# A change to a kernel

A Trainium2 kernel in raw Bass. Each change is traced through the code before it is run; then its result is given, and at the end why.

## The inputs

From the reference program:

~~~python
kernel_name = 'mk_xattn_ffn_d1_seqx_r4_502e00'
~~~

The reference program's inputs, by name, type and shape:

~~~text
x: float32 [2, 1024, 256]
ctx_1024: float32 [2, 154, 256]
mask_BxSxS2_bk0: bool [2, 1024, 154]
L0_xattn_W_attn: float32 [256, 512]
L0_ffn_gate_w: float32 [8, 256]
L0_ffn_w1: float32 [8, 256, 256]
L0_ffn_b1: float32 [8, 256]
L0_ffn_w2: float32 [8, 256, 256]
L0_ffn_b2: float32 [8, 256]
L0_ffn_w3: float32 [8, 256, 256]
L0_ffn_b3: float32 [8, 256]
L0_ffn_sw1: float32 [512, 256]
L0_ffn_sw2: float32 [512, 256]
L0_ffn_sw3: float32 [256, 512]
~~~

## The kernel

This version passes the check below.

~~~python
import numpy as np
import concourse.bass as bass
from concourse import mybir
from contextlib import ExitStack
F32 = mybir.dt.float32
BF16 = mybir.dt.bfloat16
I32 = mybir.dt.int32
U8 = mybir.dt.uint8
U32 = mybir.dt.uint32
ALU = mybir.AluOpType
ACT = mybir.ActivationFunctionType
AX = mybir.AxisListType
B, S, KEYS, D = 2, 1024, 154, 256
H, E, TOP, I = 256, 8, 2, 512
P = 128
KD = D // P
TILES = B * S // P
G = 4
GROUPS = TILES // G
GT = G * P
IC = I // P
SLOTS = TOP * TILES + E - 1
U = 3
assert SLOTS % U == 0
XR = 8
GR = 4
EPS = 1e-5
FAR = -1e30
ORDER = [("qk", 0), ("pt", 0), ("pv", 0), ("ht", 0)]
ORDER += [("qk", 1), ("s", 0, 0), ("pt", 1), ("s", 0, 1), ("pv", 1), ("s", 0, 2), ("ht", 1)]
ORDER += [("qk", 2), ("s", 0, 3), ("pt", 2), ("zo", 0), ("pv", 2), ("s", 1, 0), ("ht", 2)]
ORDER += [("qk", 3), ("s", 1, 1), ("pt", 3), ("s", 1, 2), ("pv", 3), ("s", 1, 3), ("ht", 3)]
ORDER += [("choose",), ("zo", 1), ("place",)]
ORDER += [("xs", 0), ("s", 2, 0), ("xs", 1), ("s", 2, 1), ("xs", 2), ("s", 2, 2), ("xs", 3), ("s", 2, 3)]
ORDER += [("xs", 4), ("zo", 2), ("xs", 5), ("xs", 6), ("xs", 7)]
ORDER += [("s", 3, 0), ("s", 3, 1), ("s", 3, 2), ("s", 3, 3), ("zo", 3)]
def build(nc, x_in, xt_in, ctx_in, mask_in, wa_in, wb_in, gate_in, w13_in, b13_in, w2_in, b2_in,
          sw1_in, sw2_in, sw3_in, out, xs_dram, ys_dram):
    stack = ExitStack()
    with stack:
        def sb(name, shape, dt=F32):
            return stack.enter_context(nc.sbuf_tensor(name, shape, dt))
        def ps(name, shape, dt=F32):
            return stack.enter_context(nc.psum_tensor(name, shape, dt))
        def sem(name):
            return stack.enter_context(nc.semaphore(name))
        ident = sb("ident", [P, P])
        before = sb("before", [P, P], BF16)
        ones = sb("ones", [P, P], BF16)
        expert8 = sb("expert8", [P, E])
        slot_no = sb("slot_no", [1, SLOTS])
        half = sb("half", [P, G])
        zeros = sb("zeros", [P, D])
        w13 = sb("w13", [P, E, KD, 2 * H])
        w2 = sb("w2", [P, E, KD, D])
        sw1 = sb("sw1", [P, KD, I])
        sw2 = sb("sw2", [P, KD, I])
        sw3 = sb("sw3", [P, IC, D])
        b13 = sb("b13", [P, E, 2 * H])
        b2 = sb("b2", [P, E, D])
        gate = sb("gate", [P, KD, E])
        waT = sb("waT", [P, KD, D])
        wb = sb("wb", [P, KD, D])
        wbT = sb("wbT", [P, KD, D])
        def views(name, sizes, arena=None):
            n = sum(int(np.prod(shape)) for shape in sizes.values())
            arena = arena if arena is not None else sb(name, [P, n])
            found, at = {}, 0
            for key, shape in sizes.items():
                size = int(np.prod(shape))
                ap = arena[:, at:at + size]
                if len(shape) > 1:
                    names = "abcd"[:len(shape)]
                    ap = ap.rearrange(f"p ({' '.join(names)}) -> p {' '.join(names)}", **dict(zip(names, shape)))
                found[key] = ap
                at += size
            return arena, found
        arena, early = views("arena", {
            "ctx": (B, 2, D), "ctxc": (B, 2, D), "ctxT": (B, KD, 2 * P), "ctxcT": (B, KD, 2 * P), "ew": (B, 2, D),
            "xT": (KD, 2, GT), "masked": (G, KEYS), "expd": (G, KEYS), "prob": (G, 2 * P), "probT": (2, GT)})
        _, late = views("arena", {
            "xs": (XR, D), "xin": (U, D), "xinT": (U, KD, P), "u13": (U, 2 * H), "h1": (U, H), "h1T": (U, KD, P),
            "x2": (U, D), "y": (U, D), "yg": (GR, TOP, D)}, arena)
        ctx, ctxc, ctxT, ctxcT, ew = (early[k] for k in ("ctx", "ctxc", "ctxT", "ctxcT", "ew"))
        xT, masked, expd, prob, probT = (early[k] for k in ("xT", "masked", "expd", "prob", "probT"))
        xs, xin, xinT, u13, h1, h1T, x2, y, yg = late.values()
        x = sb("x", [P, TILES, D])
        mask = sb("mask", [P, TILES, KEYS], U8)
        h = sb("h", [P, TILES, D])
        hT = sb("hT", [P, GROUPS, KD, GT])
        bstat = sb("bstat", [P, 6])
        wstat = sb("wstat", [P, 6, 6])
        wmean = sb("wmean", [P, 6, 2])
        stat = sb("stat", [P, G, 6])
        mean = sb("mean", [P, 2, G, 2])
        vare = sb("vare", [P, 2, G])
        rstd = sb("rstd", [P, 2, G])
        top = sb("top", [P, G])
        nbias = sb("nbias", [P, G])
        total = sb("total", [P, G])
        scaled = sb("scaled", [P, G])
        rinv = sb("rinv", [P, G])
        gated = sb("gated", [P, 2, GT])
        hz = sb("hz", [P, IC, GT])
        logit = sb("logit", [P, TILES, E])
        best = sb("best", [P, TOP, TILES])
        equal = sb("equal", [P, TILES, E])
        number = sb("number", [P, TILES])
        chosen = sb("chosen", [P, TOP, TILES, E])
        rest = sb("rest", [P, TILES, E])
        expl = sb("expl", [P, TILES, E])
        part = sb("part", [P, TILES, E])
        weight = sb("weight", [P, TOP, TILES])
        lsum = sb("lsum", [P, TILES])
        either = sb("either", [P, TILES + 1, E], BF16)
        count = sb("count", [P, E], I32)
        ntile = sb("ntile", [P, E], I32)
        cum = sb("cum", [P, 4, E // 2 + E])
        base = sb("base", [P, E])
        spot = sb("spot", [P, TILES, E])
        place = sb("place", [P, TOP, TILES])
        place_i = sb("place_i", [P, TOP, TILES], U32)
        ended = sb("ended", [1, SLOTS, E])
        owner_f = sb("owner_f", [1, SLOTS])
        owner = sb("owner", [1, SLOTS], I32)
        pA = ps("pA", [P, G, D])
        pT = ps("pT", [P, 2, 512])
        pZ = ps("pZ", [P, 2, 512])
        pO = ps("pO", [P, G, D])
        pU = [pA[:, 0:2, :].rearrange("p a b -> p (a b)"), pA[:, 2:4, :].rearrange("p a b -> p (a b)"), pT[:, 0, :]]
        pXT = pT[:, 1, 0:KD * P]
        pHT = pZ[:, 0, 0:KD * P]
        p2 = [pZ[:, 1, 0:D], pO[:, 0, :], pO[:, 2, :]]
        s_const = sem("s_const")
        s_sel = sem("s_sel")
        s_x = [sem(f"s_xload{g}") for g in range(GROUPS)]
        s_xT = [sem(f"s_xT{g}") for g in range(2)]
        s_ctx = sem("s_ctx")
        s_ctx0 = sem("s_ctx0")
        s_wa = sem("s_wa")
        s_mask = sem("s_mask")
        s_gate = sem("s_gate")
        s_sw = sem("s_sw")
        s_we = sem("s_we")
        s_fill = sem("s_fill")
        s_center = sem("s_center")
        s_prepT = sem("s_prepT")
        s_prepE = sem("s_prepE")
        s_ewT = sem("s_ewT")
        s_ew = sem("s_ew")
        s_var = sem("s_var")
        s_eps = sem("s_eps")
        s_rstd = sem("s_rstd")
        s_qk = sem("s_qk")
        s_masked = sem("s_masked")
        s_nbias = sem("s_nbias")
        s_exp = sem("s_exp")
        s_prob = sem("s_prob")
        s_pt = sem("s_pt")
        s_ptA = sem("s_ptA")
        s_ptD = sem("s_ptD")
        s_pv = sem("s_pv")
        s_x1 = sem("s_x1")
        s_h = sem("s_h")
        s_ht = sem("s_ht")
        s_hTa = sem("s_hTa")
        s_hTd = sem("s_hTd")
        s_lg = sem("s_lg")
        s_logit = sem("s_logit")
        s_z1 = sem("s_z1")
        s_z2 = sem("s_z2")
        s_gated = sem("s_gated")
        s_hz = sem("s_hz")
        s_zo = sem("s_zo")
        s_zadd = sem("s_zadd")
        s_lmax = sem("s_lmax")
        s_expl = sem("s_expl")
        s_either = sem("s_either")
        s_rank = sem("s_rank")
        s_owner = sem("s_owner")
        s_xs = sem("s_xs")
        s_scat = [sem(f"s_scat{i}") for i in range(XR)]
        s_xin = [sem(f"s_xin{i}") for i in range(U)]
        s_xinP = sem("s_xinP")
        s_xinT = sem("s_xinT")
        s_u = sem("s_u")
        s_u13 = sem("s_u13")
        s_h1 = sem("s_h1")
        s_h1P = sem("s_h1P")
        s_h1T = sem("s_h1T")
        s_p2 = sem("s_p2")
        s_x2 = sem("s_x2")
        s_y = sem("s_y")
        s_yout = [sem(f"s_yout{i}") for i in range(U)]
        s_yg = [sem(f"s_yg{i}") for i in range(GR)]
        s_sum = sem("s_sum")
        s_out = sem("s_out")
        s_dve = sem("s_dve")
        xT_v = xt_in.rearrange("(k p) n -> p k n", p=P)
        x_v = x_in.rearrange("(t p) d -> p t d", p=P)
        xs_v = xs_dram.rearrange("(j p) d -> j p d", p=P)
        ys_v = ys_dram.rearrange("(j p) d -> j p d", p=P)
        out_v = out.rearrange("(t p) d -> t p d", p=P)
        LAST = SLOTS // U - 1
        def need(engine, semaphore, value):
            if not isinstance(value, int) or value > 0:
                engine.wait_ge(semaphore, value)
        def over_tiles(engine, tile):
            for n in range(2):
                for s in range(U):
                    tile(n * U + s, s, n)
            with engine.Fori(2, LAST) as n:
                for s in range(U):
                    tile(n * U + s, s, n)
            for s in range(U):
                tile(LAST * U + s, s, LAST)
        def is_first(j, lag):
            return isinstance(j, int) and j < lag
        def is_last(j, lead):
            return isinstance(j, int) and j + lead >= SLOTS
        block = stack.enter_context(nc.Block())
        @block.sync
        def _(sp):
            def load_group(g):
                if g >= 2:
                    sp.wait_ge(s_pv, g - 1)
                sp.dma_start(xT[:, :, g % 2, :], xT_v[:, :, g * GT:(g + 1) * GT]).then_inc(s_xT[g % 2], 16)
                sp.dma_start(x[:, g * G:(g + 1) * G, :], x_v[:, g * G:(g + 1) * G, :]).then_inc(s_x[g], 16)
            sp.wait_ge(s_ctx0, 1)
            sp.dma_start(ctx[:, :, 0, :], ctx_in[:, 0:P, :].rearrange("b p d -> p b d")).then_inc(s_ctx, 16)
            sp.dma_start(ctx[0:KEYS - P, :, 1, :], ctx_in[:, P:KEYS, :].rearrange("b p d -> p b d")).then_inc(s_ctx, 16)
            load_group(0)
            sp.dma_start(mask[:], mask_in).then_inc(s_mask, 16)
            sp.dma_start(gate[:], gate_in).then_inc(s_gate, 16)
            load_group(1)
            sp.dma_start(sw1[:], sw1_in).then_inc(s_sw, 16)
            sp.dma_start(sw2[:], sw2_in).then_inc(s_sw, 16)
            sp.dma_start(sw3[:], sw3_in).then_inc(s_sw, 16)
            load_group(2)
            load_group(3)
            sp.wait_ge(s_const, 1)
            sp.dma_start(xs_dram.rearrange("(j p) d -> p j d", p=P),
                         zeros[:].rearrange("p (o d) -> p o d", o=1).to_broadcast([P, SLOTS, D])).then_inc(s_fill, 16)
            sp.dma_start(w13[:], w13_in).then_inc(s_we, 16)
            sp.dma_start(w2[:], w2_in).then_inc(s_we, 16)
            sp.dma_start(b13[:], b13_in.to_broadcast([P, E, 2 * H])).then_inc(s_we, 16)
            sp.dma_start(b2[:], b2_in.to_broadcast([P, E, D])).then_inc(s_we, 16)
            for i in range(XR):
                sp.wait_ge(s_scat[i], 16 * (TOP * TILES // XR))
            def load(j, s):
                sp.dma_start(xin[:, s, :], xs_v[j]).then_inc(s_xin[s], 16)
            def store(j, s):
                sp.wait_ge(s_y, j + 1)
                sp.dma_start(ys_v[j], y[:, s, :]).then_inc(s_yout[s], 16)
            for j in range(U):
                load(j, j)
            def tile(j, s, n):
                if not is_last(j, U):
                    sp.wait_ge(s_xinP, j + 1)
                    load(j + U, s)
                if not is_first(j, 2):
                    store(j - 2, (s + 1) % U)
            over_tiles(sp, tile)
            store(SLOTS - 2, U - 2)
            store(SLOTS - 1, U - 1)
            for t in range(TILES):
                sp.wait_ge(s_sum, t + 1)
                sp.dma_start(out_v[t], x[:, t, :]).then_inc(s_out, 16)
            sp.wait_ge(s_out, 16 * TILES)
        @block.gpsimd
        def _(pool):
            nc.gpsimd.memset(ctx[:], 0.0).then_inc(s_ctx0, 1)
            nc.gpsimd.memset(ident[:], 0.0).then_inc(s_sel, 1)
            nc.gpsimd.memset(ones[:], 1.0).then_inc(s_sel, 1)
            nc.gpsimd.memset(half[:], -0.5).then_inc(s_sel, 1)
            nc.gpsimd.memset(prob[:], 0.0).then_inc(s_sel, 1)
            nc.gpsimd.memset(either[:], 0.0).then_inc(s_sel, 1)
            nc.gpsimd.memset(cum[:], 0.0).then_inc(s_sel, 1)
            nc.gpsimd.iota(expert8[:], pattern=[[1, E]], base=-E, channel_multiplier=0,
                           allow_small_or_imprecise_dtypes=True).then_inc(s_sel, 1)
            nc.gpsimd.iota(slot_no[:], pattern=[[1, SLOTS]], base=0, channel_multiplier=0,
                           allow_small_or_imprecise_dtypes=True).then_inc(s_sel, 1)
            pool.wait_ge(s_sel, 8)
            nc.gpsimd.affine_select(out=ident[:], in_=ident[:], compare_op=ALU.not_equal, fill=1.0, base=0,
                                    pattern=[[-1, P]], channel_multiplier=1).then_inc(s_sel, 1)
            nc.gpsimd.affine_select(out=before[:], in_=ones[:], compare_op=ALU.is_gt, fill=0.0, base=0,
                                    pattern=[[1, P]], channel_multiplier=-1).then_inc(s_sel, 1)
            nc.gpsimd.memset(zeros[:], 0.0).then_inc(s_const, 1)
            for stage in ORDER:
                if stage[0] in ("qk", "pv"):
                    n = 2 * stage[1] + (stage[0] == "pv")
                    if n == 0:
                        pool.wait_ge(s_sel, 10)
                    pool.wait_ge(s_var, n + 1)
                    nc.gpsimd.tensor_tensor(rstd[:, n % 2, :], vare[:, n % 2, :], half[:], ALU.pow).then_inc(s_rstd, 1)
            pool.wait_ge(s_fill, 16)
            for n in range(TOP * TILES):
                t, k = n // TOP, n % TOP
                pool.wait_ge(s_xs, n + 1)
                nc.gpsimd.indirect_dma_start(
                    out=xs_dram, out_offset=bass.IndirectOffsetOnAxis(ap=place_i[:, k, t:t + 1], axis=0),
                    in_=xs[:, n % XR, :], in_offset=None).then_inc(s_scat[n % XR], 16)
            for s in range(U):
                pool.wait_ge(s_yout[s], 16 * (SLOTS // U))
            for t in range(TILES):
                if t >= GR:
                    pool.wait_ge(s_sum, t - GR + 1)
                for k in range(TOP):
                    nc.gpsimd.indirect_dma_start(
                        out=yg[:, t % GR, k, :], out_offset=None, in_=ys_dram,
                        in_offset=bass.IndirectOffsetOnAxis(ap=place_i[:, k, t:t + 1], axis=0)
                    ).then_inc(s_yg[t % GR], 16)
        @block.scalar
        def _(act):
            act.dma_start(waT[:], wa_in).then_inc(s_wa, 16)
            act.dma_start(wb[:], wb_in).then_inc(s_wa, 16)
            for n, (dst, bank) in enumerate([(ctxT[:, 0], 0), (ctxT[:, 1], 1), (ctxcT[:, 0], 0), (ctxcT[:, 1], 1), (wbT[:], 0)]):
                act.wait_ge(s_prepT, n + 1)
                nc.scalar.activation(dst.rearrange("p k n -> p (k n)"), pT[:, bank, :], ACT.Copy).then_inc(s_prepE, 1)
            for b in range(B):
                act.wait_ge(s_ewT, b + 1)
                nc.scalar.activation(ew[:, b].rearrange("p k n -> p (k n)"), pZ[:, b, :], ACT.Copy).then_inc(s_ew, 1)
            n_s = 0
            for stage in ORDER:
                name, g = stage[0], stage[1] if len(stage) > 1 else None
                if name == "qk":
                    act.wait_ge(s_nbias, g + 1)
                    if g:
                        act.wait_ge(s_prob, g)
                    for i in range(G):
                        nc.scalar.activation(expd[:, i, :], masked[:, i, :], ACT.Exp, bias=nbias[:, i:i + 1],
                                             scale=rstd[:, 0, i:i + 1], accum_out=total[:, i:i + 1]).then_inc(s_exp, 1)
                if name == "pt":
                    act.wait_ge(s_pt, g + 1)
                    if g:
                        act.wait_ge(s_pv, g)
                    nc.scalar.activation(probT[:, 0, :], pT[:, 0, :], ACT.Copy).then_inc(s_ptA, 1)
                if name == "ht":
                    act.wait_ge(s_ht, g + 1)
                    nc.scalar.activation(hT[:, g, 0, :], pT[:, 0, :], ACT.Copy).then_inc(s_hTa, 1)
                if name == "s":
                    act.wait_ge(s_z1, n_s + 1)
                    if n_s >= 2:
                        act.wait_ge(s_hz, n_s - 1)
                    nc.scalar.activation(gated[:, n_s % 2, :], pZ[:, 0, :], ACT.Silu).then_inc(s_gated, 1)
                    n_s += 1
                if name == "choose":
                    act.wait_ge(s_lmax, 1)
                    nc.scalar.activation(expl[:], part[:], ACT.Exp).then_inc(s_expl, 1)
            def xin_copy(j, s):
                act.wait_ge(s_xinP, j + 1)
                nc.scalar.activation(xinT[:, s].rearrange("p k n -> p (k n)"), pXT, ACT.Copy).then_inc(s_xinT, 1)
            xin_copy(0, 0)
            xin_copy(1, 1)
            def tile(j, s, n):
                if not is_last(j, 2):
                    xin_copy(j + 2, (s + 2) % U)
                act.wait_ge(s_u13, j + 1)
                nc.scalar.activation(h1[:, s, :], u13[:, s, 0:H], ACT.Silu).then_inc(s_h1, 1)
            over_tiles(act, tile)
        @block.tensor
        def _(pe):
            pe.wait_ge(s_sel, 10)
            pe.wait_ge(s_ctx, 32)
            def turn(dst, src):
                return nc.tensor.transpose(dst, src, ident[:])
            for n, (src, bank) in enumerate([(ctx[:, 0], 0), (ctx[:, 1], 1), (ctxc[:, 0], 0), (ctxc[:, 1], 1), (wb, 0)]):
                if n >= 2:
                    pe.wait_ge(s_prepE, n - 1)
                    pe.wait_ge(s_center, min(n - 1, 3))
                for k in range(KD):
                    for c in range(2):
                        last = turn(pT[:, bank, (2 * k + c) * P:(2 * k + c + 1) * P], src[:, c, k * P:(k + 1) * P])
                last.then_inc(s_prepT, 1)
            pe.wait_ge(s_wa, 32)
            for b in range(B):
                for c in range(2):
                    for k in range(KD):
                        last = nc.tensor.matmul(pZ[:, b, c * D:(c + 1) * D], ctxT[:, b, k, c * P:(c + 1) * P], waT[:, k, :],
                                                start=(k == 0), stop=(k == KD - 1))
                last.then_inc(s_ewT, 1)
            pe.wait_ge(s_prepE, 5)
            pe.wait_ge(s_ew, 2)
            n_s = n_z = 0
            for stage in ORDER:
                name, g = stage[0], stage[1] if len(stage) > 1 else None
                b = g // (GROUPS // B) if g is not None else None
                if name == "qk":
                    pe.wait_ge(s_xT[g % 2], 16 * (g // 2 + 1))
                    if g:
                        pe.wait_ge(s_x1, g)
                    for i in range(G):
                        for k in range(KD):
                            last = nc.tensor.matmul(pA[:, i, 0:KEYS], xT[:, k, g % 2, i * P:(i + 1) * P],
                                                    ctxcT[:, b, k, 0:KEYS], start=(k == 0), stop=(k == KD - 1))
                    last.then_inc(s_qk, 1)
                if name == "pt":
                    pe.wait_ge(s_prob, g + 1)
                    if g:
                        pe.wait_ge(s_logit, g)
                    for c in range(2):
                        for i in range(G):
                            last = turn(pT[:, c, i * P:(i + 1) * P], prob[:, i, c * P:(c + 1) * P])
                    last.then_inc(s_pt, 1)
                if name == "pv":
                    pe.wait_ge(s_ptA, g + 1)
                    pe.wait_ge(s_ptD, g + 1)
                    for i in range(G):
                        cols = slice(i * P, (i + 1) * P)
                        for k in range(KD):
                            nc.tensor.matmul(pA[:, i, :], xT[:, k, g % 2, cols], wbT[:, k, :], start=(k == 0), stop=False)
                        for c in range(2):
                            last = nc.tensor.matmul(pA[:, i, :], probT[:, c, cols], ew[:, b, c, :], start=False, stop=(c == 1))
                    last.then_inc(s_pv, 1)
                if name == "ht":
                    pe.wait_ge(s_h, g + 1)
                    for k in range(KD):
                        for i in range(G):
                            last = turn(pT[:, k, i * P:(i + 1) * P], h[:, g * G + i, k * P:(k + 1) * P])
                    last.then_inc(s_ht, 1)
                    pe.wait_ge(s_hTa, g + 1)
                    pe.wait_ge(s_hTd, g + 1)
                    if g == 0:
                        pe.wait_ge(s_gate, 16)
                    for i in range(G):
                        for k in range(KD):
                            last = nc.tensor.matmul(pT[:, 0, i * E:(i + 1) * E], hT[:, g, k, i * P:(i + 1) * P], gate[:, k, :],
                                                    start=(k == 0), stop=(k == KD - 1))
                    last.then_inc(s_lg, 1)
                if name == "s":
                    c = stage[2]
                    if n_s == 0:
                        pe.wait_ge(s_sw, 48)
                    else:
                        pe.wait_ge(s_gated, n_s)
                    for k in range(KD):
                        last = nc.tensor.matmul(pZ[:, 0, :], sw1[:, k, c * P:(c + 1) * P], hT[:, g, k, :],
                                                start=(k == 0), stop=(k == KD - 1))
                    last.then_inc(s_z1, 1)
                    if n_s:
                        pe.wait_ge(s_hz, n_s)
                    for k in range(KD):
                        last = nc.tensor.matmul(pZ[:, 1, :], sw2[:, k, c * P:(c + 1) * P], hT[:, g, k, :],
                                                start=(k == 0), stop=(k == KD - 1))
                    last.then_inc(s_z2, 1)
                    n_s += 1
                if name == "zo":
                    pe.wait_ge(s_hz, n_s)
                    if n_z:
                        pe.wait_ge(s_zadd, n_z)
                    for i in range(G):
                        for c in range(IC):
                            last = nc.tensor.matmul(pO[:, i, :], hz[:, c, i * P:(i + 1) * P], sw3[:, c, :],
                                                    start=(c == 0), stop=(c == IC - 1))
                    last.then_inc(s_zo, 1)
                    n_z += 1
                if name == "place":
                    pe.wait_ge(s_either, 1)
                    cols = (TILES + 1) * E
                    nc.tensor.matmul(pT[:, 0, 0:cols], before[:], either[:].rearrange("p t e -> p (t e)"), start=True, stop=False)
                    for d in range(1, TILES + 1):
                        last = nc.tensor.matmul(pT[:, 0, d * E:cols], ones[:],
                                                either[:, 0:TILES + 1 - d, :].rearrange("p t e -> p (t e)"),
                                                start=False, stop=(d == TILES))
                    last.then_inc(s_rank, 1)
            pe.wait_ge(s_we, 64)
            pe.wait_ge(s_owner, 1)
            pe.wait_ge(s_zadd, GROUPS)
            def owner_of(j):
                return pe.value_load(owner[0:1, bass.ds(j, 1)], min_val=0, max_val=E - 1)
            def turn_in(j, s, n):
                pe.wait_ge(s_xin[s], 16 * (n + 1))
                need(pe, s_xinT, j)
                for k in range(KD):
                    last = turn(pXT[:, k * P:(k + 1) * P], xin[:, s, k * P:(k + 1) * P])
                last.then_inc(s_xinP, 1)
            def inner(j, s):
                e = owner_of(j)
                pe.wait_ge(s_xinT, j + 1)
                need(pe, s_u13, j + 1 - U)
                for k in range(KD):
                    last = nc.tensor.matmul(pU[s], xinT[:, s, k, :], w13[:, bass.ds(e, 1), k, :], start=(k == 0), stop=(k == KD - 1))
                last.then_inc(s_u, 1)
            def turn_h1(j, s):
                pe.wait_ge(s_h1, j + 1)
                need(pe, s_h1T, j)
                for k in range(KD):
                    last = turn(pHT[:, k * P:(k + 1) * P], h1[:, s, k * P:(k + 1) * P])
                last.then_inc(s_h1P, 1)
            def outer(j, s):
                e = owner_of(j)
                pe.wait_ge(s_h1T, j + 1)
                need(pe, s_x2, j + 1 - U)
                for k in range(KD):
                    last = nc.tensor.matmul(p2[s], h1T[:, s, k, :], w2[:, bass.ds(e, 1), k, :], start=(k == 0), stop=(k == KD - 1))
                last.then_inc(s_p2, 1)
            turn_in(0, 0, 0)
            turn_in(1, 1, 0)
            def tile(j, s, n):
                inner(j, s)
                if not is_first(j, 1):
                    turn_h1(j - 1, (s + 2) % U)
                if not is_last(j, 2):
                    turn_in(j + 2, (s + 2) % U, n + (s + 2) // U)
                if not is_first(j, 2):
                    outer(j - 2, (s + 1) % U)
            over_tiles(pe, tile)
            turn_h1(SLOTS - 1, U - 1)
            outer(SLOTS - 2, U - 2)
            outer(SLOTS - 1, U - 1)
        @block.vector
        def _(dve):
            chain = [0]
            def link(ins):
                chain[0] += 1
                ins.then_inc(s_dve, 1)
                dve.wait_ge(s_dve, chain[0])
            V = nc.vector
            dve.wait_ge(s_ctx, 32)
            for n in range(4):
                link(V.bn_stats(wstat[:, n, :], ctx[:, n // 2, n % 2, :]))
            for n in range(4):
                link(V.bn_aggr(wmean[:, n, :], wstat[:, n, :]))
            for n in range(4):
                ins = V.tensor_scalar(ctxc[:, n // 2, n % 2, :], ctx[:, n // 2, n % 2, :], wmean[:, n, 0:1], None, ALU.subtract)
                if n % 2:
                    ins.then_inc(s_center, 1)
            dve.wait_ge(s_wa, 32)
            for n in range(KD):
                link(V.bn_stats(wstat[:, 4 + n, :], wb[:, n, :]))
            for n in range(KD):
                link(V.bn_aggr(wmean[:, 4 + n, :], wstat[:, 4 + n, :]))
            for n in range(KD):
                ins = V.tensor_scalar(wb[:, n, :], wb[:, n, :], wmean[:, 4 + n, 0:1], None, ALU.subtract)
            ins.then_inc(s_center, 1)
            dve.wait_ge(s_sel, 10)
            def variances(g, which):
                for i in range(G):
                    ins = V.bn_stats(stat[:, i, :], x[:, g * G + i, :])
                link(ins)
                for i in range(G):
                    ins = V.bn_aggr(mean[:, which, i, :], stat[:, i, :])
                link(ins)
                V.tensor_scalar(vare[:, which, :], mean[:, which, :, 1], EPS, None, ALU.add).then_inc(s_var, 1)
            n_s = n_z = n_x = 0
            for stage in ORDER:
                name, g = stage[0], stage[1] if len(stage) > 1 else None
                if name == "qk":
                    dve.wait_ge(s_x[g], 16)
                    variances(g, 0)
                    dve.wait_ge(s_qk, g + 1)
                    if g == 0:
                        dve.wait_ge(s_mask, 16)
                    else:
                        dve.wait_ge(s_exp, G * g)
                    link(V.scalar_tensor_tensor(masked[:], mask[:, g * G:(g + 1) * G, :], FAR, pA[:, :, 0:KEYS], ALU.mult, ALU.add))
                    link(V.tensor_reduce(top[:], masked[:], AX.X, ALU.max))
                    dve.wait_ge(s_rstd, 2 * g + 1)
                    V.scalar_tensor_tensor(nbias[:], top[:], -1.0, rstd[:, 0, :], ALU.mult, ALU.mult).then_inc(s_nbias, 1)
                    dve.wait_ge(s_exp, G * (g + 1))
                    link(V.tensor_tensor(scaled[:], total[:], rstd[:, 0, :], ALU.mult))
                    link(V.reciprocal(rinv[:], scaled[:]))
                    if g:
                        dve.wait_ge(s_pt, g)
                    for i in range(G):
                        ins = V.tensor_scalar(prob[:, i, 0:KEYS], expd[:, i, :], rinv[:, i:i + 1], None, ALU.mult)
                    ins.then_inc(s_prob, 1)
                if name == "pt":
                    dve.wait_ge(s_pt, g + 1)
                    if g:
                        dve.wait_ge(s_pv, g)
                    V.tensor_copy(probT[:, 1, :], pT[:, 1, :]).then_inc(s_ptD, 1)
                if name == "pv":
                    dve.wait_ge(s_pv, g + 1)
                    for i in range(G):
                        t = g * G + i
                        ins = V.scalar_tensor_tensor(x[:, t, :], pA[:, i, :], rstd[:, 0, i:i + 1], x[:, t, :], ALU.mult, ALU.add)
                    ins.then_inc(s_x1, 1)
                    dve.wait_ge(s_x1, g + 1)
                    variances(g, 1)
                    dve.wait_ge(s_rstd, 2 * g + 2)
                    for i in range(G):
                        t = g * G + i
                        ins = V.tensor_scalar(h[:, t, :], x[:, t, :], mean[:, 1, i, 0:1], rstd[:, 1, i:i + 1], ALU.subtract, ALU.mult)
                    ins.then_inc(s_h, 1)
                if name == "ht":
                    dve.wait_ge(s_ht, g + 1)
                    V.tensor_copy(hT[:, g, 1, :], pT[:, 1, :]).then_inc(s_hTd, 1)
                    dve.wait_ge(s_lg, g + 1)
                    V.tensor_copy(logit[:, g * G:(g + 1) * G, :].rearrange("p t e -> p (t e)"), pT[:, 0, 0:G * E]).then_inc(s_logit, 1)
                if name == "s":
                    c = stage[2]
                    dve.wait_ge(s_z2, n_s + 1)
                    dve.wait_ge(s_gated, n_s + 1)
                    if c == 0 and n_z:
                        dve.wait_ge(s_zo, n_z)
                    V.tensor_tensor(hz[:, c, :], gated[:, n_s % 2, :], pZ[:, 1, :], ALU.mult).then_inc(s_hz, 1)
                    n_s += 1
                if name == "zo":
                    dve.wait_ge(s_zo, n_z + 1)
                    for i in range(0, G, 2):
                        t = g * G + i
                        ins = V.tensor_tensor(x[:, t:t + 2, :], pO[:, i:i + 2, :], x[:, t:t + 2, :], ALU.add)
                    ins.then_inc(s_zadd, 1)
                    n_z += 1
                if name == "choose":
                    def spread(ap):
                        return ap.rearrange("p (t o) -> p t o", o=1).to_broadcast([P, TILES, E])
                    numbers = expert8[:].rearrange("p (o e) -> p o e", o=1).to_broadcast([P, TILES, E])
                    def pick(k, src):
                        link(V.tensor_reduce(best[:, k, :], src, AX.X, ALU.max))
                        link(V.tensor_tensor(equal[:], src, spread(best[:, k, :]), ALU.is_equal))
                        link(V.tensor_tensor(equal[:], equal[:], numbers, ALU.mult))
                        link(V.tensor_reduce(number[:], equal[:], AX.X, ALU.min))
                        link(V.tensor_tensor(chosen[:, k], numbers, spread(number[:]), ALU.is_equal))
                    dve.wait_ge(s_logit, GROUPS)
                    pick(0, logit[:])
                    link(V.scalar_tensor_tensor(rest[:], chosen[:, 0], FAR, logit[:], ALU.mult, ALU.add))
                    pick(1, rest[:])
                    V.tensor_tensor(either[:, 0:TILES, :], chosen[:, 0], chosen[:, 1], ALU.add).then_inc(s_either, 1)
                    V.tensor_tensor(part[:], logit[:], spread(best[:, 0, :]), ALU.subtract).then_inc(s_lmax, 1)
                    dve.wait_ge(s_expl, 1)
                    link(V.tensor_reduce(lsum[:], expl[:], AX.X, ALU.add))
                    link(V.reciprocal(weight[:, 0, :], lsum[:]))
                    link(V.tensor_tensor(rest[:], expl[:], chosen[:, 1], ALU.mult))
                    link(V.tensor_reduce(lsum[:], rest[:], AX.X, ALU.add))
                    link(V.tensor_tensor(weight[:, 1, :], lsum[:], weight[:, 0, :], ALU.mult))
                if name == "place":
                    dve.wait_ge(s_rank, 1)
                    ranks = pT[:, 0, 0:TILES * E].rearrange("p (t e) -> p t e", e=E)
                    link(V.tensor_scalar(count[:], pT[:, 0, TILES * E:(TILES + 1) * E], float(P - 1), None, ALU.add))
                    link(V.tensor_scalar(ntile[:], count[:], P.bit_length() - 1, None, ALU.logical_shift_right))
                    lo = E // 2
                    link(V.tensor_copy(cum[:, 0, lo:], ntile[:]))
                    for n, d in enumerate((1, 2, 4)):
                        link(V.tensor_tensor(cum[:, n + 1, lo:], cum[:, n, lo:], cum[:, n, lo - d:lo - d + E], ALU.add))
                    link(V.tensor_tensor(base[:], cum[:, 3, lo:], cum[:, 0, lo:], ALU.subtract))
                    link(V.scalar_tensor_tensor(spot[:], base[:].rearrange("p (o e) -> p o e", o=1).to_broadcast([P, TILES, E]),
                                                float(P), ranks, ALU.mult, ALU.add))
                    for k in range(TOP):
                        link(V.tensor_tensor(rest[:], spot[:], chosen[:, k], ALU.mult))
                        link(V.tensor_reduce(place[:, k, :], rest[:], AX.X, ALU.add))
                    link(V.tensor_copy(place_i[:], place[:]))
                    link(V.tensor_tensor(ended[:], cum[0:1, 3, lo:].rearrange("p (o e) -> p o e", o=1).to_broadcast([1, SLOTS, E]),
                                         slot_no[:].rearrange("p (j o) -> p j o", o=1).to_broadcast([1, SLOTS, E]), ALU.is_le))
                    link(V.tensor_reduce(owner_f[:], ended[:], AX.X, ALU.add))
                    V.tensor_scalar(owner[:], owner_f[:], float(E - 1), None, ALU.min).then_inc(s_owner, 1)
                if name == "xs":
                    for n in range(4 * g, 4 * g + 4):
                        t, k = n // TOP, n % TOP
                        if n >= XR:
                            dve.wait_ge(s_scat[n % XR], 16 * (n // XR))
                        V.tensor_scalar(xs[:, n % XR, :], h[:, t, :], weight[:, k, t:t + 1], None, ALU.mult).then_inc(s_xs, 1)
            dve.wait_ge(s_we, 64)
            dve.wait_ge(s_owner, 1)
            def owner_of(j):
                return dve.value_load(owner[0:1, bass.ds(j, 1)], min_val=0, max_val=E - 1)
            def add_b13(j, s):
                e = owner_of(j)
                dve.wait_ge(s_u, j + 1)
                need(dve, s_h1, j + 1 - U)
                need(dve, s_y, j + 1 - U)
                V.tensor_tensor(u13[:, s, :], pU[s], b13[:, bass.ds(e, 1), :].rearrange("p o n -> p (o n)"), ALU.add).then_inc(s_u13, 1)
            def h1_copy(j, s):
                dve.wait_ge(s_h1P, j + 1)
                V.tensor_copy(h1T[:, s].rearrange("p k n -> p (k n)"), pHT).then_inc(s_h1T, 1)
            def result(j, s, n):
                e = owner_of(j)
                dve.wait_ge(s_p2, j + 1)
                V.tensor_tensor(x2[:, s, :], p2[s], b2[:, bass.ds(e, 1), :].rearrange("p o n -> p (o n)"), ALU.add).then_inc(s_x2, 1)
                need(dve, s_yout[s], 16 * n)
                dve.wait_ge(s_x2, j + 1)
                V.tensor_tensor(y[:, s, :], x2[:, s, :], u13[:, s, H:2 * H], ALU.mult).then_inc(s_y, 1)
            def tile(j, s, n):
                add_b13(j, s)
                if not is_first(j, 1):
                    h1_copy(j - 1, (s + 2) % U)
                if not is_first(j, 2):
                    result(j - 2, (s + 1) % U, n if s == 2 else n - 1)
            over_tiles(dve, tile)
            h1_copy(SLOTS - 1, U - 1)
            result(SLOTS - 2, U - 2, LAST)
            result(SLOTS - 1, U - 1, LAST)
            for t in range(TILES):
                dve.wait_ge(s_yg[t % GR], 16 * TOP * (t // GR + 1))
                link(V.tensor_tensor(x[:, t, :], x[:, t, :], yg[:, t % GR, 0, :], ALU.add))
                V.tensor_tensor(x[:, t, :], x[:, t, :], yg[:, t % GR, 1, :], ALU.add).then_inc(s_sum, 1)
def kernel(x, ctx_1024, mask_BxSxS2_bk0, L0_xattn_W_attn, L0_ffn_gate_w, L0_ffn_w1, L0_ffn_b1, L0_ffn_w2, L0_ffn_b2,
           L0_ffn_w3, L0_ffn_b3, L0_ffn_sw1, L0_ffn_sw2, L0_ffn_sw3):
    import concourse.bacc as bacc
    from concourse.bass_utils import run_bass_kernel_spmd
    def chunks(w):
        w = np.asarray(w)
        w = w.reshape(*w.shape[:-2], w.shape[-2] // P, P, w.shape[-1])
        return np.ascontiguousarray(np.moveaxis(w, -2, 0))
    def T(w):
        return np.swapaxes(np.asarray(w), -1, -2)
    flat = np.asarray(x).reshape(B * S, D)
    arrays = {
        "x": flat,
        "xt": T(flat),
        "ctx": ctx_1024,
        "mask": np.moveaxis(np.asarray(mask_BxSxS2_bk0).reshape(TILES, P, KEYS), 1, 0),
        "wa": chunks(T(L0_xattn_W_attn)[:D]),
        "wb": chunks(np.asarray(L0_xattn_W_attn)[:, D:]),
        "gate": chunks(T(L0_ffn_gate_w)),
        "w13": chunks(np.concatenate([T(L0_ffn_w1), T(L0_ffn_w3)], axis=-1)),
        "b13": np.concatenate([np.asarray(L0_ffn_b1), np.asarray(L0_ffn_b3)], axis=-1)[None],
        "w2": chunks(T(L0_ffn_w2)),
        "b2": np.asarray(L0_ffn_b2)[None],
        "sw1": chunks(T(L0_ffn_sw1)),
        "sw2": chunks(T(L0_ffn_sw2)),
        "sw3": chunks(T(L0_ffn_sw3)),
    }
    nc = bacc.Bacc("TRN2", target_bir_lowering=False, num_devices=1)
    args, given = [], {}
    for name, a in arrays.items():
        a = np.ascontiguousarray(a)
        given[f"in_{name}"] = a
        args.append(nc.dram_tensor(f"in_{name}", a.shape, mybir.dt.from_np(a.dtype), kind="ExternalInput").ap())
    out = nc.dram_tensor("out", (B * S, D), F32, kind="ExternalOutput").ap()
    xs_dram = nc.dram_tensor("xs_sorted", (SLOTS * P, D), F32, kind="Internal").ap()
    ys_dram = nc.dram_tensor("ys_sorted", (SLOTS * P, D), F32, kind="Internal").ap()
    build(nc, *args, out, xs_dram, ys_dram)
    r = run_bass_kernel_spmd(nc, [given], core_ids=[0])
    return r.results[0]["out"].reshape(B, S, D)
~~~

## The check

Each version is built for the chip and then run in the instruction-level simulator with its race detector on. The run must end, and the outputs must be finite and agree with the reference within bounds. A version can fail by a data race, a semaphore race, a deadlock, NaN or inf, wrong values, a read of memory that it has not written, or a refusal by the build. The simulator fills memory that was never written with NaN and refuses most reads of bytes that still belong to an earlier tile.

## Change 1, to the kernel above

~~~diff
--- before.py
+++ after.py
@@ -23,7 +23,8 @@
 U = 3
 assert SLOTS % U == 0
 XR = 8
-GR = 4
+XW = D + 1
+NOWHERE = 1e6
 EPS = 1e-5
 FAR = -1e30
 ORDER = [("qk", 0), ("pt", 0), ("pv", 0), ("ht", 0)]
@@ -50,7 +51,9 @@
         expert8 = sb("expert8", [P, E])
         slot_no = sb("slot_no", [1, SLOTS])
         half = sb("half", [P, G])
-        zeros = sb("zeros", [P, D])
+        padding = sb("padding", [P, XW])
+        place_out = sb("place_out", [P, TILES, TOP])
+        index = sb("index", [P, U], U32)
         w13 = sb("w13", [P, E, KD, 2 * H])
         w2 = sb("w2", [P, E, KD, D])
         sw1 = sb("sw1", [P, KD, I])
@@ -79,11 +82,11 @@
             "ctx": (B, 2, D), "ctxc": (B, 2, D), "ctxT": (B, KD, 2 * P), "ctxcT": (B, KD, 2 * P), "ew": (B, 2, D),
             "xT": (KD, 2, GT), "masked": (G, KEYS), "expd": (G, KEYS), "prob": (G, 2 * P), "probT": (2, GT)})
         _, late = views("arena", {
-            "xs": (XR, D), "xin": (U, D), "xinT": (U, KD, P), "u13": (U, 2 * H), "h1": (U, H), "h1T": (U, KD, P),
-            "x2": (U, D), "y": (U, D), "yg": (GR, TOP, D)}, arena)
+            "xs": (XR, XW), "xin": (U, XW), "xinT": (U, KD, P), "u13": (U, 2 * H), "h1": (U, H), "h1T": (U, KD, P),
+            "x2": (U, D), "y": (U, D)}, arena)
         ctx, ctxc, ctxT, ctxcT, ew = (early[k] for k in ("ctx", "ctxc", "ctxT", "ctxcT", "ew"))
         xT, masked, expd, prob, probT = (early[k] for k in ("xT", "masked", "expd", "prob", "probT"))
-        xs, xin, xinT, u13, h1, h1T, x2, y, yg = late.values()
+        xs, xin, xinT, u13, h1, h1T, x2, y = late.values()
         x = sb("x", [P, TILES, D])
         mask = sb("mask", [P, TILES, KEYS], U8)
         h = sb("h", [P, TILES, D])
@@ -192,14 +195,18 @@
         s_x2 = sem("s_x2")
         s_y = sem("s_y")
         s_yout = [sem(f"s_yout{i}") for i in range(U)]
-        s_yg = [sem(f"s_yg{i}") for i in range(GR)]
+        s_yg = [sem(f"s_yg{t}") for t in range(TILES)]
+        s_index = sem("s_index")
+        s_half = sem("s_half")
         s_sum = sem("s_sum")
         s_out = sem("s_out")
         s_dve = sem("s_dve")
         xT_v = xt_in.rearrange("(k p) n -> p k n", p=P)
         x_v = x_in.rearrange("(t p) d -> p t d", p=P)
         xs_v = xs_dram.rearrange("(j p) d -> j p d", p=P)
-        ys_v = ys_dram.rearrange("(j p) d -> j p d", p=P)
+        ys_v = ys_dram.rearrange("(t p k) d -> t p (k d)", p=P, k=TOP)
+        yg = [h[:, 2 * t:2 * t + 2, :].rearrange("p k d -> p (k d)") for t in range(TILES // 2)]
+        yg += [hT[:, g, k, :] for g in range(GROUPS) for k in range(KD)]
         out_v = out.rearrange("(t p) d -> t p d", p=P)
         LAST = SLOTS // U - 1
         def need(engine, semaphore, value):
@@ -238,9 +245,9 @@
             sp.dma_start(sw3[:], sw3_in).then_inc(s_sw, 16)
             load_group(2)
             load_group(3)
-            sp.wait_ge(s_const, 1)
+            sp.wait_ge(s_const, 2)
             sp.dma_start(xs_dram.rearrange("(j p) d -> p j d", p=P),
-                         zeros[:].rearrange("p (o d) -> p o d", o=1).to_broadcast([P, SLOTS, D])).then_inc(s_fill, 16)
+                         padding[:].rearrange("p (o d) -> p o d", o=1).to_broadcast([P, SLOTS, XW])).then_inc(s_fill, 16)
             sp.dma_start(w13[:], w13_in).then_inc(s_we, 16)
             sp.dma_start(w2[:], w2_in).then_inc(s_we, 16)
             sp.dma_start(b13[:], b13_in.to_broadcast([P, E, 2 * H])).then_inc(s_we, 16)
@@ -249,20 +256,18 @@
                 sp.wait_ge(s_scat[i], 16 * (TOP * TILES // XR))
             def load(j, s):
                 sp.dma_start(xin[:, s, :], xs_v[j]).then_inc(s_xin[s], 16)
-            def store(j, s):
-                sp.wait_ge(s_y, j + 1)
-                sp.dma_start(ys_v[j], y[:, s, :]).then_inc(s_yout[s], 16)
             for j in range(U):
                 load(j, j)
             def tile(j, s, n):
                 if not is_last(j, U):
                     sp.wait_ge(s_xinP, j + 1)
+                    sp.wait_ge(s_index, j + 1)
                     load(j + U, s)
-                if not is_first(j, 2):
-                    store(j - 2, (s + 1) % U)
             over_tiles(sp, tile)
-            store(SLOTS - 2, U - 2)
-            store(SLOTS - 1, U - 1)
+            for s in range(U):
+                sp.wait_ge(s_yout[s], 16 * (SLOTS // U))
+            for t in range(TILES):
+                sp.dma_start(yg[t], ys_v[t]).then_inc(s_yg[t], 16)
             for t in range(TILES):
                 sp.wait_ge(s_sum, t + 1)
                 sp.dma_start(out_v[t], x[:, t, :]).then_inc(s_out, 16)
@@ -285,7 +290,10 @@
                                     pattern=[[-1, P]], channel_multiplier=1).then_inc(s_sel, 1)
             nc.gpsimd.affine_select(out=before[:], in_=ones[:], compare_op=ALU.is_gt, fill=0.0, base=0,
                                     pattern=[[1, P]], channel_multiplier=-1).then_inc(s_sel, 1)
-            nc.gpsimd.memset(zeros[:], 0.0).then_inc(s_const, 1)
+            nc.gpsimd.memset(padding[:, 0:D], 0.0).then_inc(s_const, 1)
+            nc.gpsimd.memset(padding[:, D:XW], NOWHERE).then_inc(s_const, 1)
+            nc.gpsimd.iota(place_out[:], pattern=[[P * TOP, TILES], [1, TOP]], base=0, channel_multiplier=TOP,
+                           allow_small_or_imprecise_dtypes=True).then_inc(s_const, 1)
             for stage in ORDER:
                 if stage[0] in ("qk", "pv"):
                     n = 2 * stage[1] + (stage[0] == "pv")
@@ -300,16 +308,15 @@
                 nc.gpsimd.indirect_dma_start(
                     out=xs_dram, out_offset=bass.IndirectOffsetOnAxis(ap=place_i[:, k, t:t + 1], axis=0),
                     in_=xs[:, n % XR, :], in_offset=None).then_inc(s_scat[n % XR], 16)
-            for s in range(U):
-                pool.wait_ge(s_yout[s], 16 * (SLOTS // U))
-            for t in range(TILES):
-                if t >= GR:
-                    pool.wait_ge(s_sum, t - GR + 1)
-                for k in range(TOP):
-                    nc.gpsimd.indirect_dma_start(
-                        out=yg[:, t % GR, k, :], out_offset=None, in_=ys_dram,
-                        in_offset=bass.IndirectOffsetOnAxis(ap=place_i[:, k, t:t + 1], axis=0)
-                    ).then_inc(s_yg[t % GR], 16)
+            bound = pool.to_reg(TOP * B * S - 1)
+            def scatter(j, s):
+                pool.wait_ge(s_index, j + 1)
+                pool.wait_ge(s_y, j + 1)
+                nc.gpsimd.indirect_dma_start(
+                    out=ys_dram, out_offset=bass.IndirectOffsetOnAxis(ap=index[:, s:s + 1], axis=0),
+                    in_=y[:, s, :], in_offset=None, bounds_check=bound, oob_is_err=False).then_inc(s_yout[s], 16)
+            for j in range(SLOTS):
+                scatter(j, j % U)
         @block.scalar
         def _(act):
             act.dma_start(waT[:], wa_in).then_inc(s_wa, 16)
@@ -347,14 +354,16 @@
                 if name == "choose":
                     act.wait_ge(s_lmax, 1)
                     nc.scalar.activation(expl[:], part[:], ACT.Exp).then_inc(s_expl, 1)
-            def xin_copy(j, s):
+            def xin_copy(j, s, n):
                 act.wait_ge(s_xinP, j + 1)
                 nc.scalar.activation(xinT[:, s].rearrange("p k n -> p (k n)"), pXT, ACT.Copy).then_inc(s_xinT, 1)
-            xin_copy(0, 0)
-            xin_copy(1, 1)
+                need(act, s_yout[s], 16 * n)
+                nc.scalar.activation(index[:, s:s + 1], xin[:, s, D:XW], ACT.Copy).then_inc(s_index, 1)
+            xin_copy(0, 0, 0)
+            xin_copy(1, 1, 0)
             def tile(j, s, n):
                 if not is_last(j, 2):
-                    xin_copy(j + 2, (s + 2) % U)
+                    xin_copy(j + 2, (s + 2) % U, n + (s + 2) // U)
                 act.wait_ge(s_u13, j + 1)
                 nc.scalar.activation(h1[:, s, :], u13[:, s, 0:H], ACT.Silu).then_inc(s_h1, 1)
             over_tiles(act, tile)
@@ -534,6 +543,7 @@
                 ins = V.tensor_scalar(wb[:, n, :], wb[:, n, :], wmean[:, 4 + n, 0:1], None, ALU.subtract)
             ins.then_inc(s_center, 1)
             dve.wait_ge(s_sel, 10)
+            dve.wait_ge(s_const, 3)
             def variances(g, which):
                 for i in range(G):
                     ins = V.bn_stats(stat[:, i, :], x[:, g * G + i, :])
@@ -650,7 +660,8 @@
                         t, k = n // TOP, n % TOP
                         if n >= XR:
                             dve.wait_ge(s_scat[n % XR], 16 * (n // XR))
-                        V.tensor_scalar(xs[:, n % XR, :], h[:, t, :], weight[:, k, t:t + 1], None, ALU.mult).then_inc(s_xs, 1)
+                        V.tensor_copy(xs[:, n % XR, D:XW], place_out[:, t, k:k + 1])
+                        V.tensor_scalar(xs[:, n % XR, 0:D], h[:, t, :], weight[:, k, t:t + 1], None, ALU.mult).then_inc(s_xs, 1)
             dve.wait_ge(s_we, 64)
             dve.wait_ge(s_owner, 1)
             def owner_of(j):
@@ -681,10 +692,16 @@
             h1_copy(SLOTS - 1, U - 1)
             result(SLOTS - 2, U - 2, LAST)
             result(SLOTS - 1, U - 1, LAST)
+            def add(t, k, done):
+                V.tensor_tensor(x[:, t, :], x[:, t, :], yg[t][:, k * D:(k + 1) * D], ALU.add).then_inc(done, 1)
             for t in range(TILES):
-                dve.wait_ge(s_yg[t % GR], 16 * TOP * (t // GR + 1))
-                link(V.tensor_tensor(x[:, t, :], x[:, t, :], yg[:, t % GR, 0, :], ALU.add))
-                V.tensor_tensor(x[:, t, :], x[:, t, :], yg[:, t % GR, 1, :], ALU.add).then_inc(s_sum, 1)
+                dve.wait_ge(s_yg[t], 16)
+                add(t, 0, s_half)
+                if t:
+                    dve.wait_ge(s_half, t)
+                    add(t - 1, 1, s_sum)
+            dve.wait_ge(s_half, TILES)
+            add(TILES - 1, 1, s_sum)
 def kernel(x, ctx_1024, mask_BxSxS2_bk0, L0_xattn_W_attn, L0_ffn_gate_w, L0_ffn_w1, L0_ffn_b1, L0_ffn_w2, L0_ffn_b2,
            L0_ffn_w3, L0_ffn_b3, L0_ffn_sw1, L0_ffn_sw2, L0_ffn_sw3):
     import concourse.bacc as bacc
@@ -719,8 +736,8 @@
         given[f"in_{name}"] = a
         args.append(nc.dram_tensor(f"in_{name}", a.shape, mybir.dt.from_np(a.dtype), kind="ExternalInput").ap())
     out = nc.dram_tensor("out", (B * S, D), F32, kind="ExternalOutput").ap()
-    xs_dram = nc.dram_tensor("xs_sorted", (SLOTS * P, D), F32, kind="Internal").ap()
-    ys_dram = nc.dram_tensor("ys_sorted", (SLOTS * P, D), F32, kind="Internal").ap()
+    xs_dram = nc.dram_tensor("xs_sorted", (SLOTS * P, XW), F32, kind="Internal").ap()
+    ys_dram = nc.dram_tensor("ys_tokens", (B * S * TOP, D), F32, kind="Internal").ap()
     build(nc, *args, out, xs_dram, ys_dram)
     r = run_bass_kernel_spmd(nc, [given], core_ids=[0])
     return r.results[0]["out"].reshape(B, S, D)
~~~

### Trace

1. Hunks in order.
   - Constants: GR goes; XW = 257 and NOWHERE = 1e6 arrive.
   - SBUF: `zeros` goes; `padding` [128,257], `place_out` [128,16,2] and `index` [128,3] U32 arrive.
   - Arena: `xs` and `xin` rows widen to 257 and the `yg` region goes.
   - Semaphores and views: `s_yg` becomes 16 semaphores; `s_index` and `s_half` arrive; `ys_v` becomes token ordered; `yg[t]` aliases `h` and `hT`.
   - SP: fill from `padding` after `s_const` 2; `load` also waits `s_index`; the stores go; 16 plain loads of `yg` are added.
   - Pool: two memsets, an iota, then 39 `scatter` calls replace the gathers.
   - ACT: `xin_copy` gains a wait on `s_yout` and an activation into `index`.
   - DVE: waits `s_const` 3, copies `place_out` into column 256 of `xs`, and adds `yg` through `s_half`.
   - DRAM: `xs_sorted` is 257 wide; `ys_tokens` is [4096,256].

2. Space. The growth is 4 bytes for `padding` over `zeros`, 128 for `place_out` and 12 for `index`, 144 bytes in all. The arena is sized by the early set, 10448 floats. The new late set is 2056+771+768+1536+768+768+768+768 = 8203 floats, so it fits. The tensors before the change come to about 207,550 bytes against about 212,800 usable, so about 5,100 remain after the growth. Twelve more `s_yg` and two more semaphores stay below the 256 on the core, of which some are reserved.

3. Do the shifted late regions race with early ones? `xs` now spans 0..2056 and touches the first 8 columns of `ctxT`. PE reads `ctxT` before any `qk`, and DVE waits on every `s_qk` before it writes `xs`. `u13` at 3595..5131 overlaps `ctxcT`, `ew` and the start of `xT`; DVE writes it after `s_u`, which PE raises after its last `pv`. `y` at 7435..8203 overlaps `masked` and `expd`; ACT's reads there are covered by `s_exp` 16. This holds.

4. Indices. `place_out` holds 256t + 2p + k, from pattern [[256,16],[1,2]] and channel multiplier 2. `ys_v` splits rows as `(t p k)`, row 256t + 2p + k, so the two agree. t=0, p=0, k=0 gives 0; t=15, p=127, k=1 gives 3840+254+1 = 4095, equal to the bound 2*2*1024-1. Padding rows carry 1e6, above the bound, with `oob_is_err=False`. Each of the 4096 rows is therefore named once. Column 256 of `xs` is written by DVE's `tensor_copy` ahead of the `tensor_scalar` that raises `s_xs`.

5. The `yg` aliases. `h[:, 2t:2t+2, :]` gives 512 floats for t 0..7, and `hT[:, g, k, :]` gives 512 for t 8..15. The last reads of `h` (xs stages on DVE, `ht` on PE) and of `hT` (`s` stages on PE) precede the expert loop. SP loads `yg` only after all three `s_yout` reach 16*13 = 208. Ordered.

6. Operands. The new ACT instruction reads fp32 SBUF and writes a 4-byte U32 SBUF column. Pool works only in SBUF and DRAM. `index` is written by ACT before `scatter` passes `s_index`. `xin` column 256 arrives with the load, and PE's wait on `s_xin`, followed by `s_xinP`, orders ACT's read. SP's reload of `xin` waits both `s_xinP` and `s_index`. No operand here is illegal.

7. Slot counts on `s_yout`. For j = 3n+s, n scatters on slot s precede it, so `need(act, s_yout[s], 16 * n)` is the right number: j=0,1,2 give 0, j=3 gives 16, j=20 (s=2, n=6) gives 96, j=38 gives 192. It protects `index[:, s]` from being overwritten while a scatter still reads it. Scatter 3 cannot be in flight beside scatter 0, because `s_index` 4 follows that wait. The counts are sound; what they depend on is still open.

8. Can the ACT wait be met where it stands? ACT order at the start:
   - `xin_copy(0,0,0)` and `xin_copy(1,1,0)`, no wait on `s_yout`.
   - tile 0: `xin_copy(2,2,0)`, then `act.wait_ge(s_u13, 1)` and h1 of slot 0, giving `s_h1` = 1.
   - tile 1: `xin_copy(3, 0, 0+(1+2)//3)`, so n = 1. After the copy into `xinT` comes `s_yout[0]` >= 16. Only afterwards come the index activation and h1 of slot 1, which would give `s_h1` = 2.

9. Who raises `s_yout[0]` to 16? Only `scatter(0, 0)` on Pool, which waits `s_y` >= 1. `s_y` is first raised by `result(0, 0, 0)`. DVE calls `result(j - 2, ...)` in tile 2, after `add_b13(2, 2)` and `h1_copy(1, 1)`.
   - `add_b13(2)` waits `s_u` >= 3. PE `inner(2)` needs `s_xinT` >= 3, raised in ACT tile 0, and `s_u13` >= 0, so it passes.
   - `h1_copy(1)` waits `s_h1P` >= 2. PE raises that in `turn_h1(1, 1)`, called in PE tile 2, behind `pe.wait_ge(s_h1, 2)`.
   - `s_h1` = 2 is the ACT instruction standing behind `s_yout[0]` >= 16.

10. Does some other path break this ring? PE `outer(0)` comes after `turn_h1(1)` in tile 2, so even `s_p2` for slot 0 is behind the same wait. DVE cannot reach `result(0)` any other way, since its stream is in program order, and the Trainium skill's ScalarE and VectorE queues are strict FIFO. Pool has only `scatter(0)` pending and no earlier source for `s_yout`. SP's old `store`, which previously raised `s_yout`, is gone; in the old code only DVE waited on `s_yout`, one slot-turn behind its own `y`, and ACT never did. The ring is ACT (`s_yout[0]`) to Pool (`s_y`) to DVE (`s_h1P`) to PE (`s_h1`) to ACT.

11. General trip: ACT tile j needs scatter j-1, which needs `result(j-1)` in DVE tile j+1, behind `h1_copy(j)`, which needs ACT's h1 of tile j. The ring would hold at every j >= 1, and it first closes at j = 1, independent of timing or data.

12. Remaining places. The tail adds order `s_half` t before `add(t-1, 1)`, so each second add follows its first. `s_const` 2 covers both padding memsets under Pool's issue order, and DVE's 3 is the full count. Neither is met before the stall in a way that fails.

13. Weighing. Layout, row numbering, bounds and aliasing close. The ACT wait on `s_yout[0]` in tile 1 is certain on every schedule and leaves four engines waiting on each other, with SP behind them. The forecast is a deadlock early in the expert loop.

Verdict before the run: it deadlocks (chance of passing: 3 in 100).

### Result

The version deadlocked.

~~~text
DeadlockException: Deadlock detected!
simulate(): machine quiescent with 18 timeline(s) still parked — deadlock:
  core 0 I-1229: parked on SemWait { wait: SyncWait { sync_type: semaphore, id: 167, ant_name: Some("s_h1"), wait_mode: sem_ge_imm, wait_value: Some(2), wait_reg: None }, receive_overhead_ns: 12 }
  core 0 I-2424: parked on SemWait { wait: SyncWait { sync_type: semaphore, id: 168, ant_name: Some("s_h1P"), wait_mode: sem_ge_imm, wait_value: Some(2), wait_reg: None }, receive_overhead_ns: 7 }
  core 0 I-366: parked on SemWait { wait: SyncWait { sync_type: semaphore, id: 172, ant_name: Some("s_y"), wait_mode: sem_ge_imm, wait_value: Some(1), wait_reg: None }, receive_overhead_ns: 8 }
  core 0 I-603: parked on SemWait { wait: SyncWait { sync_type: semaphore, id: 173, ant_name: Some("s_yout0"), wait_mode: sem_ge_imm, wait_value: Some(16), wait_reg: None }, receive_overhead_ns: 8 }
[cut]
~~~

## Trying a fix

Steps 8 to 10 found this ring. The message parks its four waits: `s_yout0` 16 (ACT), `s_y` 1 (Pool), `s_h1P` 2 (DVE), `s_h1` 2 (PE); the rest is cut. The index write must stand behind the `h1` whose result frees its column.

~~~diff
--- before.py
+++ after.py
@@ -355,16 +355,16 @@
                     act.wait_ge(s_lmax, 1)
                     nc.scalar.activation(expl[:], part[:], ACT.Exp).then_inc(s_expl, 1)
-            def xin_copy(j, s, n):
+            def xin_copy(j, s):
                 act.wait_ge(s_xinP, j + 1)
                 nc.scalar.activation(xinT[:, s].rearrange("p k n -> p (k n)"), pXT, ACT.Copy).then_inc(s_xinT, 1)
+            xin_copy(0, 0)
+            xin_copy(1, 1)
+            def tile(j, s, n):
+                if not is_last(j, 2):
+                    xin_copy(j + 2, (s + 2) % U)
+                act.wait_ge(s_u13, j + 1)
+                nc.scalar.activation(h1[:, s, :], u13[:, s, 0:H], ACT.Silu).then_inc(s_h1, 1)
                 need(act, s_yout[s], 16 * n)
                 nc.scalar.activation(index[:, s:s + 1], xin[:, s, D:XW], ACT.Copy).then_inc(s_index, 1)
-            xin_copy(0, 0, 0)
-            xin_copy(1, 1, 0)
-            def tile(j, s, n):
-                if not is_last(j, 2):
-                    xin_copy(j + 2, (s + 2) % U, n + (s + 2) // U)
-                act.wait_ge(s_u13, j + 1)
-                nc.scalar.activation(h1[:, s, :], u13[:, s, 0:H], ACT.Silu).then_inc(s_h1, 1)
             over_tiles(act, tile)
         @block.tensor
~~~

In ACT tile j the wait now asks for scatter j-3. That needs `result(j-3)`, behind `turn_h1(j-2)` and `turn_in(j+1)`, whose load needs `s_index` j-1; earlier ACT tiles supply all of these. The 39 tiles give 39 index writes, and SP's reload still waits for each. No space is added. The remaining risk is a fault that the stall hid, in the bounded scatter, the conversion to U32 or the `yg` tail; those read as sound. Chance of passing: 85 in 100.

The patched version passed the check.

The run confirms that the ring is gone and that the bounded scatter, the U32 conversion and the `yg` tail pass; the patched version was not run on a chip. The patch cures the fault. It gives up the index's two-tile lookahead, so each reload of `xin` also follows the Silu of its tile. By the code, one `index` column per tile, without the wait on `s_yout`, would mend it too. "The index write must stand behind the `h1` whose result frees its column" asks too little: in change 1 the write for tile m already stood behind the `h1` of tile m-3, whose result frees the column. It must also stand behind the `h1` of tile m-2, since DVE runs `h1_copy(m-2)` before `result(m-3)`. "SP's reload still waits for each" is false for the last three of 39: there are 36 reloads.

## Why change 1 failed

The rule comes from the code's in-order streams: a wait must be met without anything that stands later in its own stream. Before the change ACT never waited on `s_yout`, and the offsets in `place_i` were written once; DVE's wait for its `y` slot asked for a tile three back. Each engine runs its own instruction stream and the ring depends on no timing or data, so a chip would hang as well; not run.

The trace in hindsight. The forecast of the trace was right, and steps 8 to 10 decided it.

Step 10 is false in "in the old code only DVE waited on `s_yout`": Pool also ran `pool.wait_ge(s_yout[s], 16 * (SLOTS // U))` before its gathers. Step 11 is false in "The ring would hold at every j >= 1": with SLOTS = 39, `is_last(j, 2)` drops the copy at j = 37 and 38, so it is 1 to 36. Neither changes the finding.

The recounted space, arena offsets and `s_yout` counts agree with the code. The patched version's pass settles, for the simulator only, the doubts on the `yg` aliases, the row numbering and the `s_const` counts, since it keeps those lines.

To carry over. When a wait is added to protect a reused buffer in a software pipeline, follow its increment back through every engine and check that no link needs an instruction standing later in the waiting engine's own stream; here the lookahead of `xin_copy(j + 2)` outran the two-tile lag of `result(j - 2)`.
